# A change to a kernel

A Trainium2 kernel in Tile. Each change is traced through the code before it is run; then its result is given, and at the end why.

## The reference

~~~python
import numpy as np
import jax
import jax.numpy as jnp
def _softmax(x, axis=-1):
    return jax.nn.softmax(x, axis=axis)
def _gelu(x):
    return jax.nn.gelu(x, approximate=True)
def _silu(x):
    return jax.nn.silu(x)
def _sigmoid(x):
    return jax.nn.sigmoid(x)
def _layernorm(x, axis=-1, eps=1e-05):
    m = jnp.mean(x, axis=axis, keepdims=True)
    v = jnp.var(x, axis=axis, keepdims=True)
    return (x - m) / jnp.sqrt(v + eps)
def _scatter_add(tgt, idx, src, axis=0):
    return tgt.at[idx].add(src)
def _segment_sum(src, seg, n):
    return jax.ops.segment_sum(src, seg, n)
kernel_name = 'mk_gnn_resnorm_d1_gnn_r8_b42399'
def setup_inputs(seed: int=0):
    np.random.seed(seed)
    _w = jnp.asarray
    def _rec_inputs():
        import jax
        import jax.numpy as jnp
        _gk = jax.random.key(seed)
        x = -0.000202 + 1 * jax.random.normal(jax.random.fold_in(_gk, 1), (12500, 128), jnp.float32)
        _s = jax.random.randint(jax.random.fold_in(_gk, 2), (200000,), 0, 12500, jnp.int32)
        _d = jax.random.randint(jax.random.fold_in(_gk, 3), (200000,), 0, 12500, jnp.int32)
        _loop = jnp.arange(12500, dtype=jnp.int32)
        src = jnp.concatenate([_s, _d, _loop])
        dst = jnp.concatenate([_d, _s, _loop])
        _o = jnp.argsort(dst, stable=True)
        src = src[_o]
        dst = dst[_o]
        return (x, src, dst)
    x, src, dst = _rec_inputs()
    def _L0_gnn_setup():
        import jax, jax.numpy as jnp
        import numpy as np
        N_NODES = 6250
        N_EDGES = 100000
        IN_FEAT = 128
        OUT_FEAT = 128
        key = jax.random.key(seed)
        ks = jax.random.split(key, 9)
        s = 1.0 / np.sqrt(IN_FEAT)
        return {'x': jax.random.normal(ks[0], (N_NODES, IN_FEAT), dtype=jnp.float32), 'src': jax.random.randint(ks[1], (N_EDGES,), 0, N_NODES), 'dst': jax.random.randint(ks[2], (N_EDGES,), 0, N_NODES), 'W1': jax.random.uniform(ks[3], (IN_FEAT, OUT_FEAT), jnp.float32, -s, s), 'b1': jax.random.uniform(ks[4], (OUT_FEAT,), jnp.float32, -s, s), 'W2': jax.random.uniform(ks[5], (OUT_FEAT, 1), jnp.float32, -s, s), 'b2': jax.random.uniform(ks[6], (1,), jnp.float32, -s, s), 'W4': jax.random.uniform(ks[7], (IN_FEAT, OUT_FEAT), jnp.float32, -s, s), 'b4': jax.random.uniform(ks[8], (OUT_FEAT,), jnp.float32, -s, s)}
    _L0_gnn_all = _L0_gnn_setup()
    _L0_gnn_in = {k: v for k, v in _L0_gnn_all.items() if k in ('W1', 'b1', 'W2', 'b2', 'W4', 'b4')}
    del _L0_gnn_all
    return {'x': x, 'src': src, 'dst': dst, 'L0_gnn_W1': _L0_gnn_in['W1'], 'L0_gnn_b1': _L0_gnn_in['b1'], 'L0_gnn_W2': _L0_gnn_in['W2'], 'L0_gnn_b2': _L0_gnn_in['b2'], 'L0_gnn_W4': _L0_gnn_in['W4'], 'L0_gnn_b4': _L0_gnn_in['b4']}
def reference(x, src, dst, L0_gnn_W1, L0_gnn_b1, L0_gnn_W2, L0_gnn_b2, L0_gnn_W4, L0_gnn_b4):
    import jax
    import jax.numpy as jnp
    def _L0_gnn_ref(x, src, dst, W1, b1, W2, b2, W4, b4):
        import jax, jax.numpy as jnp
        import numpy as np
        N_NODES = 6250
        N_EDGES = 100000
        IN_FEAT = 128
        OUT_FEAT = 128
        n_nodes = x.shape[0]
        theta = x[dst] - x[src]
        w = jax.nn.sigmoid(jax.nn.relu(theta @ W1 + b1) @ W2 + b2)
        w_theta = w * theta
        agg = jax.ops.segment_sum(w_theta, dst, num_segments=n_nodes)
        indeg = jax.ops.segment_sum(jnp.ones((dst.shape[0], 1), x.dtype), dst, num_segments=n_nodes)
        return agg + indeg * (x @ W4 + b4)
    x = _layernorm(x + _L0_gnn_ref(x, src, dst, L0_gnn_W1, L0_gnn_b1, L0_gnn_W2, L0_gnn_b2, L0_gnn_W4, L0_gnn_b4), axis=-1)
    return x
_drawn_inputs = setup_inputs
def setup_inputs(seed=0):
    import zlib
    import numpy as np
    out = dict(_drawn_inputs(seed))
    spreads = {}
    factors = {'L0_gnn_b1': 26.638}
    for name, (base, spread) in spreads.items():
        noise = np.random.default_rng([zlib.crc32(name.encode()), seed]).standard_normal(out[name].shape)
        drawn = base * np.exp(spread * noise) if base else spread * noise
        out[name] = jnp.asarray(drawn.astype(out[name].dtype))
    for name, factor in factors.items():
        out[name] = (out[name] * factor).astype(out[name].dtype)
    return out
~~~

## The kernel

This version passes the check below. Parts that the changes do not touch are left out, as marked.

~~~python
from contextlib import ExitStack, contextmanager
import concourse.bass as bass
import concourse.tile as tile
from concourse import mybir
from concourse.bass import IndirectOffsetOnAxis, ds
from concourse.masks import make_identity
from concourse._compat import with_exitstack
F32 = mybir.dt.float32
BF16 = mybir.dt.bfloat16
F16 = mybir.dt.float16
I32 = mybir.dt.int32
U16 = mybir.dt.uint16
AF = mybir.ActivationFunctionType
OP = mybir.AluOpType
AX = mybir.AxisListType
SP = mybir.EngineType.SP
IN_ORDER = {mybir.EngineType.PE, mybir.EngineType.DVE, mybir.EngineType.Activation}
P = 128
D = 128
K = 8
J = K // 2
# ... lines 22 to 28 stand in the diff
TG = 7
NZ = 7
NW = 4
AHEAD = 4
LB = 6
NH = 8
NX = NH // 2
FIRST = P // K
# ... lines 37 to 60 stand in the diff
NOT = P
EPS = 1e-5
# ... lines 63 to 76 left out
):
    nc = tc.nc
    N = x.shape[0]
    E = src.shape[0]
    E1 = PLAIN * BE
    NS = PLAIN - (E1 - E) // CE
    NF = PLAIN + (E - E1) // CE
# ... lines 84 to 90 stand in the diff
    n0 = len(chunks) * P * TC
    while n0 < N:
        t = max(1, (N - n0) // P)
        p_ = min(P, (N - n0) // t)
        chunks.append((n0, p_, t))
        n0 += p_ * t
    const = ctx.enter_context(tc.tile_pool(name="const", bufs=1))
# ... lines 98 to 104 stand in the diff
    placed = {0: (const.tile([P, K, PLAIN], I32, name="src0"),
                  const.tile([P, K, PLAIN], BF16, name="rel0"),
                  const.tile([P, K, PLAIN], BF16, name="off0"))}
    def set_of(s):
        s0 = 0 if s < PLAIN else PLAIN + (s - PLAIN) // P * P
# ... lines 110 to 115 left out
    def load(i):
        s0, n, full = sets[i]
        es = ep.tile([P, WE], I32, name="es")
        ed = ep.tile([P, CE + 1], I32, name="ed")
# ... lines 120 to 131 left out
        with nc.allow_non_contiguous_dma(reason="each block's first dst"):
            nc.sync.dma_start(bb[:n], bass.AP(
                tensor=dst.tensor, offset=dst.offset + e0, ap=[[SUB * CE, n // SUB], [0, SUB], [1, 1]]))
# ... lines 135 to 141 stand in the diff
        assert used_of[0] <= HT * HB * HS
# ... lines 143 to 148 stand in the diff
            nc.sync.dma_start(base_r[:, c0:c1], bass.AP(
                tensor=dst.tensor, offset=dst.offset + e0, ap=[[0, 1], [step, c1 - c0]]))
    load_bases(0, FIRST)
    wts = const.tile([P, 2, D], F32, name="wts")
    nc.sync.dma_start(wts[:, 0, :], W1)
# ... lines 154 to 167 stand in the diff
    src_g = load_first(src, FIRST, MORE)
    dst_g = load_first(dst, FIRST, MORE)
    ident_b = const.tile([P, P], BF16, name="ident_b")
# ... lines 171 to 173 left out
    iota_p = const.tile([P, 1], F32, name="iota_p")
    nc.gpsimd.iota(iota_p, pattern=[[0, 1]], base=0, channel_multiplier=1,
                   allow_small_or_imprecise_dtypes=True)
# ... lines 177 to 184 stand in the diff
    nc.vector.memset(ones_r, 1.0)
    cps = ctx.enter_context(tc.tile_pool(name="ps_c", bufs=1, space=bass.MemoryType.PSUM))
    fix = cps.tile([P, 512], F32, name="fix")
    iota_f = fix[:, :WB].rearrange("p (o m) -> p o m", o=1)
    own_f = fix[:, WB:WB + D]
# ... lines 190 to 241 stand in the diff
        nc.vector.tensor_scalar(nodes, iota_row[:, :HT], node_c, -1.0, op0=OP.add, op1=OP.mult)
        most = const.tile([P, 1], F32, name="most")
# ... lines 244 to 263 stand in the diff
    def pairs(s):
        return J if s < NF else JT
# ... lines 266 to 278 left out
    def gather(s):
        (src_i, _, _), i = set_of(s)
        for k in slots(s):
# ... lines 282 to 286 left out
            if s < NH and 0 <= at < len(table_steps):
                waits.append((table_steps[at], mybir.DependencyClass.Sync))
            for other, kind in waits:
                tc.add_manual_dep(
                    ins.ins, other.ins.name,
                    mybir.DependencyInfo(kind, mybir.DependencyReason.DATA), reason="gathers' pace")
# ... lines 293 to 302 stand in the diff
    NB = 12 + HR
    bad = const.tile([P, 12 + NB * len(sets)], F32, name="bad")
    nc.vector.memset(bad, 0.0)
    def bases(c0, c1, ps):
# ... lines 307 to 314 stand in the diff
        first = first_c[:, c0:c1]
        nc.vector.tensor_copy(first, pb)
        for h in range(SUB):
# ... lines 318 to 326 stand in the diff
        nc.vector.tensor_copy(bad[:, 0:1], base_c[:, 0:1, 0])
        nc.vector.tensor_scalar(bad[:, 1:2], base_c[:, NK - 1:, 0], -1.0, float(N - WB),
                                op0=OP.mult, op1=OP.add)
# ... lines 330 to 349 left out
        pt = ps.tile([P, 2 * P * G], F32, name="px")[:, :n]
# ... lines 351 to 355 left out
        pt = first_turned(t, ps)
# ... lines 357 to 360 left out
        nc.vector.tensor_tensor(o, pt, spread_k(first_c), op=OP.subtract)
        r = turn_r.rearrange("p (k s) -> p k s", k=K)[:, :, :m]
        nc.vector.tensor_tensor(r, pt, spread_k(base_cs), op=OP.subtract)
# ... lines 364 to 367 left out
    def place(i, scratch, es, ed, bb):
        s0, n, full = sets[i]
        es, ed, bb = es[:n], ed[:n], bb[:n]
        apart, most = hot_c
# ... lines 372 to 386 left out
        t = ep.tile([P, WE], F32, name="et")[:n]
# ... lines 388 to 391 left out
        C = -(-CE // 3)
# ... lines 393 to 406 left out
        v.tensor_sub(b[:, 4:5], b[:, 4:5], c[:, 3:4])
        v.memset(b[:, 5:7], 0.0)
# ... lines 409 to 419 stand in the diff
            left[:, :whole].rearrange("p (a m) -> p a m", m=PM),
            t[:, :whole].rearrange("p (a m) -> p a m", m=PM),
            apart[:n].rearrange("p (o m) -> p o m", o=1).to_broadcast([n, WE // PM, PM]), op=OP.add)
# ... lines 423 to 425 left out
        for r in range(HR):
# ... lines 427 to 442 left out
            hs = hs.rearrange("p (a m) -> p a m", m=HS)
            ti = hs[:, 3, :]
            v.tensor_scalar(ti, top, -float(r * HOT), None, op0=OP.add)
# ... lines 446 to 471 stand in the diff
            m = at.stop - at.start
            pw = scratch()[:n, :P * G]
            odd, count, far_on = pw[:, :m + 1], pw[:, C + 1:C + 1 + m], pw[:, 2 * C + 1:2 * C + 1 + m]
            q = ep.tile([P, P * G], F32, name="eq")[:n]
            keep, out_, mark = (q[:, i * C:i * C + m] for i in range(3))
# ... lines 477 to 491 left out
            v.tensor_scalar(out_, keep, -1.0, 1.0, op0=OP.mult, op1=OP.add)
            v.tensor_tensor_scan(count, out_, most[:n].to_broadcast([n, m]),
                                 c[:, 4:5] if j else 0.0, op0=OP.add, op1=OP.min)
# ... lines 495 to 503 stand in the diff
        v.tensor_scalar(b[:full, 1:2], c[:full, 4:5], -1.0, float(WE - BE), op0=OP.mult, op1=OP.add)
        v.tensor_add(c[:, 14:15], c[:, 14:15], c[:, 4:5])
# ... lines 506 to 526 stand in the diff
        to = ep.tile([P, WE], I32, name="ed")[:n, :BE]
        v.tensor_scalar(to, w[:, :BE], BIG.bit_length() - 1, 2 * NOT - 1,
                        op0=OP.logical_shift_right, op1=OP.bitwise_and)
        to = to.rearrange("p (e h) -> p e h", h=2)
# ... lines 531 to 534 left out
        t = ep.tile([P, WE], F32, name="et")[:n]
        nc.scalar.activation(t[:, :BP], to[:, :, 0], AF.Identity, bias=c[:, 2:3])
# ... lines 537 to 547 stand in the diff
                at = slice(k % J * P, (k % J + 1) * P)
                nc.tensor.transpose(pt[:, k, :], e[:, k // J, at], ident[:n, :n])
# ... lines 550 to 555 left out
    with tc.manual_schedule(engines={SP}), tc.tile_pool(name="work", bufs=2) as wp, tc.tile_pool(
        name="ps_y", bufs=3, space=bass.MemoryType.PSUM
    ) as ps_y, tc.tile_pool(
        name="ps_l", bufs=1, space=bass.MemoryType.PSUM
    ) as ps_l:
        parts, blocks = {}, {}
        carry = [None]
        batch = []
        ready = []
# ... lines 565 to 568 left out
        def wide():
            return ps_l.tile([P, 2 * P * G], F32, name="px")
        def table_load(c):
            n0, np_, m = chunks[c]
# ... lines 573 to 577 left out
        def table_chunk(c, xt):
# ... lines 579 to 585 stand in the diff
                g = at.stop - g0
# ... lines 587 to 589 left out
                xT = next_xT()
                nc.scalar.activation(xT[:, :g, :np_], px[:, at, :np_], AF.Copy)
                py = ps_y.tile([P, G, D], F32, name="y")[:np_, :g]
                pu = ps_l.tile([P, G, D], F32, name="pd")[:np_, :g]
# ... lines 594 to 620 stand in the diff
            with ExitStack() as stack:
# ... lines 622 to 624 left out
        def load_block(b):
            base = nc.values_load(base_b[0:1, b:b + 1], engines=[SP], min_val=0, max_val=N - WB,
                                  skip_runtime_bounds_check_because="base_b is at most N - WB")
# ... lines 628 to 648 stand in the diff
            nc.sync.dma_start(u[:WB], u_d[ds(blocks[b]["base"], WB), :])
# ... lines 650 to 683 stand in the diff
                    pd = ps_l.tile([P, G, P], F32, name="pd")
                    pd = pd.rearrange("p k e -> p (k e)").bitcast(BF16)[:, :G * P]
# ... lines 686 to 707 stand in the diff
                d["y"].append(y)
                if s < NH:
                    px = wide().rearrange("p (k e) -> p k e", e=P)
                    for j in range(J):
                        nc.tensor.transpose(px[:, j, :], rows_of(s)[:, k0 + j, :], ident)
                    xT = next_xT()
# ... lines 714 to 720 stand in the diff
            (_, rel, _), i = set_of(s)
# ... lines 722 to 729 left out
        def logits(s):
            zs = rows_of(s)
            lg = parts[s]["lg"] = wp.tile([P, K, 1], F32, name="lg")
# ... lines 733 to 785 left out
        fetches = []
# ... lines 787 to 790 left out
        fetches = [(*f, i) for i, f in enumerate(fetches)]
# ... lines 792 to 815 left out
            pd = ps_l.tile([P, G, P], F32, name="pd").rearrange("p g e -> p (g e)")[:, :w]
# ... lines 817 to 834 left out
        def hot_rows(b):
            s = b * SUB
# ... lines 837 to 855 stand in the diff
                    accum_out=lg[:, q, :])
            wx = d["wxh"] = wxh_buf[b % len(wxh_buf)]
            nc.scalar.activation(wx[:, :, D:D + 1], lg, AF.Sigmoid, bias=b2_c)
        def hot_weights(b):
# ... lines 860 to 872 stand in the diff
                                    None, op0=OP.is_equal)
        def products(to, terms, first, last):
# ... lines 875 to 880 left out
        def add_up(s):
# ... lines 882 to 886 left out
            terms = [(d["ow"][k // J][:, k % J, :], wx[:, k, :]) for k in range(K)]
# ... lines 888 to 890 left out
        def add_block(b):
            sums_of(b)
            d = blocks[b]
            terms = []
            for s in range(b * SUB, b * SUB + SUB):
# ... lines 896 to 902 stand in the diff
            d = blocks[b]
# ... lines 904 to 920 left out
        def normalize(b):
            d = blocks.pop(b)
# ... lines 923 to 946 stand in the diff
                o = wp.tile([P, D], F32, name="o", bufs=3)
                nc.vector.tensor_scalar(o[:WB], vb, mean, rstd, op0=OP.subtract, op1=OP.mult)
# ... lines 949 to 958 left out
        first = place_first_src(0, FIRST, ps_l, src_f)
# ... lines 960 to 969 left out
        with after(done[0]):
# ... lines 971 to 977 stand in the diff
        steps = [place(0, lambda: where[0](), *load(0)), "k"]
        def advance(kinds, n=1):
            for _ in range(n):
                if steps[0] is None or steps[1] not in kinds:
                    return
                steps[1] = next(steps[0], None)
                if steps[1] is None:
                    steps[0] = None
# ... lines 986 to 994 left out
            place_first_dst(FIRST, MORE, ps_l, dst_g)
# ... lines 996 to 1002 stand in the diff
            for s in (0, 1):
                one_hot(s)
                if s == 0:
                    spread_y(0)
        def early_part(s):
            b, h = divmod(s, SUB)
# ... lines 1009 to 1017 stand in the diff
                if b + 1 < W0:
# ... lines 1019 to 1037 left out
            if h and b:
                normalize(b - 1)
# ... lines 1040 to 1047 stand in the diff
            early_part(s)
        load_u(PLAIN // SUB - 1)
# ... lines 1050 to 1057 left out
        def part(s):
# ... lines 1059 to 1096 left out
            if h == 0:
                if PLAIN // SUB <= b - 1 < NK:
# ... lines 1099 to 1114 stand in the diff
            for s in range(PLAIN, NS + 4):
                part(s)
    bad_i = const.tile([P, 1], I32, name="bad_i")
    with tc.tile_pool(name="post_ps", bufs=1, space=bass.MemoryType.PSUM) as pps:
# ... lines 1119 to 1127 left out
def any_dst(tc, x, out, src, dst, wneg, wts, b1, W2, b2_c, b4, b4_r, ident, iota_row, iota_p, eps_c):
    nc = tc.nc
    N = x.shape[0]
    E = src.shape[0]
    NT = -(-N // P)
    NF = N // P
    NR = (NT + 1) * P
# ... lines 1135 to 1137 left out
    with tc.tile_pool(name="g_dram", bufs=1, space=bass.MemoryType.DRAM) as dram:
        z = dram.tile([NR, 2 * D], F32, name="z")
        acc = dram.tile([NR, AW], F32, name="acc")
        with tc.tile_pool(name="g_pre", bufs=1) as ep:
            ZW = 3 * AW
# ... lines 1143 to 1151 left out
        with tc.tile_pool(name="g_tab", bufs=2) as tp, tc.tile_pool(
# ... lines 1153 to 1171 left out
        with tc.tile_pool(name="gen1", bufs=1) as g1, tc.tile_pool(
            name="gen", bufs=2
        ) as gp, tc.tile_pool(name="gen_ps", bufs=2, space=bass.MemoryType.PSUM) as gps:
# ... lines 1175 to 1178 left out
            b1_r = g1.tile([P, D], F32, name="b1_r")
            w2_r = g1.tile([P, D], F32, name="w2_r")
# ... lines 1181 to 1242 left out
        with tc.tile_pool(name="g_fin", bufs=2) as fp, tc.tile_pool(
# ... lines 1244 to 1295 left out
~~~

## The check

Each version is built for the chip and then run in the instruction-level simulator with its race detector on. The run must end, and the outputs must be finite and agree with the reference within bounds. A version can fail by a data race, a semaphore race, a deadlock, NaN or inf, wrong values, a read of memory that it has not written, or a refusal by the build. The simulator fills memory that was never written with NaN and refuses most reads of bytes that still belong to an earlier tile. Tile gives a tile its slot at its first write; tiles of one tag take their slots in the order in which the code first writes them, while other ready work may be reordered; a deadlock over slots is found when the kernel is built.

## Change 1, to the kernel above

~~~diff
--- before.py
+++ after.py
@@ -22,7 +22,8 @@
 BE = K * P
 SUB = 2
 WB = 96
-SW = 41
+SW = 48
+HALF = 64
 AW = 130
 G = 4
 TC = 8
@@ -37,24 +38,23 @@
 MORE = 6
 PLAIN = FIRST + MORE
 HS = 32
-HR = 6
+HR = 8
 HT = 5
 HB = 16
-HX = HB + 2
+HX = HB
 HK = HR * HS
-HQ = 3
-HP = 64
-HW = HP + HK + HP
+HQ = HK // P
 HOT = P * HT
-LEADS = (0, 2, 6, 8, 10, 14)
+LEADS = (0, 2, 4, 6, 8, 10, 12, 14)
 NU = 4
 BP = J * P
-RW = BP + HW
-NO = 3
-S3 = 3 * SW
-W0 = 5
+RW = BP + HK
+NO = 2
+NY = 4
+W0 = 4
 LAST = 112
-CE = 1228
+FLAG = 15
+CE = 1293
 WE = CE + 1
 PM = 31
 BIG = 1 << 16
@@ -84,7 +84,7 @@
     TAIL = E - E1 - (NF - PLAIN) * CE
     NK = NS // SUB
     JT = -(-TAIL // (2 * P))
-    assert HQ * P == SUB * HK and HX % SUB == 0 and PLAIN % SUB == 0
+    assert HK % P == 0 and HX % SUB == 0 and PLAIN % SUB == 0 and SW < HALF and SUB * HALF == P
     assert NS == NF + 1 and NS % SUB == 0 and TAIL <= BE and SUB == 2 and N < BIG
     assert CE - TAIL >= 2 * HR * HS
     chunks = [(n0, P, TC) for n0 in range(0, N - P * TC + 1, P * TC)]
@@ -98,7 +98,6 @@
     dram = ctx.enter_context(tc.tile_pool(name="dram", bufs=1, space=bass.MemoryType.DRAM))
     z = dram.tile([N, 2 * D], F32, name="z")
     u_d = dram.tile([N, D], F32, name="u_d")
-    y3d = dram.tile([3 * N, D], BF16, name="y3d")
     ep = ctx.enter_context(tc.tile_pool(name="edges", bufs=1))
     pp = ctx.enter_context(tc.tile_pool(name="placed", bufs=2))
     sets = [(s0, min(P, NS - s0), min(P, NF - s0)) for s0 in range(PLAIN, NS, P)]
@@ -135,7 +134,7 @@
         return es, ed, bb
     src_f = load_first(src, 0, FIRST)
     of_buf = const.tile([P, HT * HB * HS], F32, name="of")
-    used_of = [2 * SUB * P]
+    used_of = [0]
     def early(n, dtype=F32):
         a = used_of[0]
         used_of[0] = a + -(-n // (2 if dtype == BF16 else 1))
@@ -143,6 +142,9 @@
         t = of_buf[:, a:used_of[0]]
         return t if dtype == F32 else t.bitcast(dtype)
     base_r = early(NS, I32)[0:1, :]
+    x2_buf = [early(D) for _ in range(W0)]
+    for t in x2_buf:
+        nc.vector.memset(t, 0.0)
     def load_bases(c0, c1):
         e0, step = (c0 * BE, BE) if c0 < PLAIN else (E1, CE)
         with nc.allow_non_contiguous_dma(reason="each part's first dst"):
@@ -154,14 +156,16 @@
     dst_f = load_first(dst, 0, FIRST)
     load_bases(FIRST, PLAIN)
     load_bases(PLAIN, NS)
-    ident = const.tile([P, P], F32, name="ident")
+    wni = const.tile([P, 2, D], F32, name="wni")
+    wneg = wni[:, 0, :]
+    ident = wni[:, 1, :]
     make_identity(nc, ident)
     rows = {}
-    for name, v in (("b1_r", b1), ("w2_r", W2), ("b4_r", b4)):
+    for name, v in (("w2_r", W2), ("b4_r", b4)):
         rows[name] = const.tile([P, D], F32, name=name)
         nc.sync.dma_start(
             rows[name], bass.AP(tensor=v.tensor, offset=v.offset, ap=[[0, P], [1, D]]))
-    b4_r, b1_r, w2_r = rows["b4_r"], rows["b1_r"], rows["w2_r"]
+    b4_r, w2_r = rows["b4_r"], rows["w2_r"]
     b2_c = const.tile([P, 1], F32, name="b2_c")
     nc.sync.dma_start(b2_c, bass.AP(tensor=b2.tensor, offset=b2.offset, ap=[[0, P], [1, 1]]))
     nc.sync.dma_start(wts[:, 1, :], W4)
@@ -177,8 +181,6 @@
     lag = const.tile([P, P], F32, name="lag")
     nc.gpsimd.iota(lag, pattern=[[-1, P]], base=0, channel_multiplier=1,
                    allow_small_or_imprecise_dtypes=True)
-    wni = const.tile([P, 2, D], F32, name="wni")
-    wneg = wni[:, 0, :]
     eps_c = const.tile([P, 1], F32, name="eps_c")
     nc.vector.memset(eps_c, EPS)
     ones_r = const.tile([1, P], F32, name="ones_r")
@@ -190,52 +192,27 @@
     w2_b = fix[:, WB + D:WB + 2 * D]
     gate = fix[:, 512 - 2 * K:].rearrange("p (i k) -> p i k", k=K)
     w2_f = w2_r.rearrange("p (o m) -> p o m", o=1)
-    YB = WB + 3
-    oh_all = const.tile([P, NO * RW], BF16, name="oh")
-    assert 2 * BE <= NO * RW
-    y3_buf = [const.tile([P, SUB, D], BF16, name=f"y3{i}") for i in range(4)]
+    oh_all = const.tile([P, NO * RW], F32, name="oh")
+    assert BE <= NO * RW
+    y2_buf = [const.tile([P, D], F32, name=f"y2{i}") for i in range(NY)]
+    for t in y2_buf:
+        nc.vector.memset(t, 0.0)
+        for h in range(SUB):
+            nc.sync.dma_start(t[h * HALF + SW:h * HALF + SW + 1, :], b1.rearrange("(o d) -> o d", o=1))
     away = const.tile([P, 1], F32, name="away")
+    mine = const.tile([P, 1], F32, name="mine")
     def constants():
         nc.vector.tensor_copy(ident_b, ident)
         nc.vector.tensor_scalar_mul(wneg, wts[:, 0, :], -1.0)
-        nc.vector.tensor_copy(wni[:, 1, :], ident)
         nc.scalar.activation(fix[:, :WB], iota_row[:, :WB], AF.Copy)
         nc.scalar.activation(w2_b, w2_r, AF.Copy)
-        nc.vector.memset(oh_all, 1.0)
-        place_c = const.tile([P, 1], F32, name="place_c")
-        third = const.tile([P, 1], I32, name="third")
-        nc.vector.tensor_scalar(third, iota_p, 21846.0, None, op0=OP.mult)
-        nc.vector.tensor_scalar(third, third, 16, None, op0=OP.logical_shift_right)
-        nc.vector.tensor_copy(place_c, third)
-        nc.vector.tensor_scalar(away, place_c, -1.0, None, op0=OP.mult)
-        term = const.tile([P, 1], F32, name="term")
-        nc.vector.scalar_tensor_tensor(term, place_c, -3.0, iota_p, op0=OP.mult, op1=OP.add)
-        used = const.tile([P, 1], F32, name="used")
-        nc.vector.tensor_scalar(used, iota_p, float(S3), -1.0, op0=OP.is_lt, op1=OP.mult)
-        m12 = const.tile([P, 1], F32, name="m12")
-        nc.vector.scalar_tensor_tensor(m12, term, 1.0, used, op0=OP.is_ge, op1=OP.mult)
-        m2 = const.tile([P, 1], F32, name="m2")
-        nc.vector.scalar_tensor_tensor(m2, term, 2.0, used, op0=OP.is_ge, op1=OP.mult)
-        yb_buf = [const.tile([P, D], F32, name=f"yb{i}") for i in range(3)]
-        bh = early(D, BF16)
-        b1_s = early(D)
-        e_c = const.tile([P, 1], F32, name="e_c")
-        nc.vector.memset(b1_s, 0.0)
-        for i in range(3):
-            nc.vector.tensor_copy(bh, b1_r)
-            nc.vector.tensor_scalar(e_c, iota_p, float(WB + i), None, op0=OP.is_equal)
-            nc.vector.scalar_tensor_tensor(b1_s, bh, e_c, b1_s, op0=OP.mult, op1=OP.add)
-            nc.vector.tensor_sub(b1_r, b1_r, bh)
-        for t in yb_buf:
-            nc.vector.tensor_copy(t[WB:, :], b1_s[WB:, :])
-        behind = early(P)
-        nc.vector.memset(behind, -4.0)
-        for i in range(3):
-            nc.vector.tensor_copy(behind[:WB, i:S3:3], lag[:WB, :SW])
-        at = behind[WB:, 3 * SW:3 * SW + 3]
-        nc.vector.tensor_scalar(at, lag[WB:, 3 * SW:3 * SW + 3], float(WB - 3 * SW), 4.25,
-                                op0=OP.is_equal, op1=OP.mult)
-        nc.vector.tensor_scalar(at, at, -4.0, None, op0=OP.add)
+        half = const.tile([P, 1], F32, name="half")
+        nc.vector.tensor_scalar(half, iota_p, float(HALF), -float(HALF), op0=OP.is_ge, op1=OP.mult)
+        nc.vector.tensor_add(half, half, iota_p)
+        nc.vector.tensor_scalar(mine, half, float(SW), None, op0=OP.is_lt)
+        nc.vector.tensor_scalar(away, half, float(SW), -2.0, op0=OP.is_gt, op1=OP.mult)
+        nc.vector.tensor_mul(half, half, mine)
+        nc.vector.tensor_sub(away, away, half)
         nodes = const.tile([P, HT], F32, name="nodes")
         node_c = const.tile([P, 1], F32, name="node_c")
         nc.vector.tensor_scalar(node_c, iota_p, float(HT), None, op0=OP.mult)
@@ -244,20 +221,20 @@
         nc.vector.memset(most, float(SW + HR * HS))
         apart = const.tile([P, PM], F32, name="apart")
         nc.vector.tensor_scalar(apart, iota_row[:, :PM], 2048.0, None, op0=OP.mult)
-        return m12, m2, yb_buf, behind, nodes, (apart, most)
+        return nodes, (apart, most)
     wx_buf = [const.tile([P, K, AW], F32, name=f"wx{i}") for i in range(NW)]
-    wxh_buf = [const.tile([P, HQ, AW], F32, name=f"wxh{i}") for i in range(2)]
+    wxh_buf = [const.tile([P, SUB * HQ, AW], F32, name=f"wxh{i}") for i in range(2)]
     for t in wxh_buf:
         nc.vector.memset(t[:, :, D + 1:], 1.0)
     tabs = const.tile([P, HR, HT, D], F32, name="tabs")
-    y3_tab = tabs.rearrange("p r t d -> p (r t d)").bitcast(BF16)[:, :2 * K * 3 * D]
-    y3_tab = y3_tab.rearrange("p (i t c d) -> p i t c d", i=2, t=K, c=3)
     xT_all = const.tile([P, HX, HK], F32, name="xT")
     xT_flat = xT_all.rearrange("p j e -> p (j e)")
     xT_buf = [xT_flat[:, i * G * P:(i + 1) * G * P].rearrange("p (g e) -> p g e", e=P)
               for i in range(2)]
     us_buf = [xT_flat[:, 2 * G * P + i * TC * D:2 * G * P + (i + 1) * TC * D]
               .rearrange("p (t d) -> p t d", d=D) for i in range(2)]
+    late_at = 2 * G * P + 2 * TC * D
+    assert late_at + 2 * NS <= HX * HK
     hot_src = const.tile([P, NU, HB * HS], F16, name="hot_src")
     hots = {}
     zbuf = [const.tile([P, K, 2 * D], F32, name=f"zbuf{i}") for i in range(NZ)]
@@ -293,10 +270,9 @@
             gathers.append(ins)
     base_b = const.tile([1, NK], I32, name="base_b")
     base_f = early(NS)[0:1, :]
-    first_c = const.tile([P, NS], F32, name="first_c")
-    base_c = const.tile([P, NK, SUB], F32, name="base_c")
+    first_c = xT_flat[:, late_at:late_at + NS]
+    base_c = xT_flat[:, late_at + NS:late_at + 2 * NS].rearrange("p (b h) -> p b h", h=SUB)
     base_cs = base_c.rearrange("p b h -> p (b h)")
-    far = const.tile([P, W0 * SUB], F32, name="far")
     first_b = const.tile([1, NS], I32, name="first_b")
     step_c = const.tile([P, NK], F32, name="step_c")
     nc.vector.memset(step_c[:, 0:1], 0.0)
@@ -307,8 +283,8 @@
         b0, b1_ = c0 // SUB, c1 // SUB
         nc.vector.tensor_scalar(base_b[:, b0:b1_], base_r[:, c0:c1:SUB], float(N - WB), None,
                                 op0=OP.min)
-        nc.vector.tensor_scalar(first_b[:, c0:c1], base_r[:, c0:c1], float(N - SW), 3.0,
-                                op0=OP.min, op1=OP.mult)
+        nc.vector.tensor_scalar(first_b[:, c0:c1], base_r[:, c0:c1], float(N - SW), None,
+                                op0=OP.min)
         nc.vector.tensor_copy(base_f[:, c0:c1], base_r[:, c0:c1])
         pb = ps.tile([P, 2 * P * G], F32, name="px")[:, :c1 - c0]
         nc.tensor.matmul(pb, ones_r, base_f[:, c0:c1], start=True, stop=True)
@@ -318,9 +294,6 @@
             nc.vector.tensor_scalar(base_c[:, b0:b1_, h], first[:, ::SUB],
                                     float(N - WB), None, op0=OP.min)
         nc.vector.tensor_scalar(first, first, float(N - SW), None, op0=OP.min)
-        if c0 == 0:
-            nc.vector.tensor_sub(far, first[:, :W0 * SUB], base_cs[:, :W0 * SUB])
-            nc.vector.memset(far[WB:, :], 0.25)
         lo = max(b0, 1)
         nc.vector.tensor_sub(step_c[:, lo:b1_], base_c[:, lo:b1_, 0], base_c[:, lo - 1:b1_ - 1, 0])
     def check_bases():
@@ -409,11 +382,8 @@
         v.tensor_add(t, t, es)
         yield "k"
         hi = ep.tile([P, HR, HS], F16, name="hi")[:n]
-        hd = ep.tile([P, 2, HW], BF16, name="hd")[:n]
-        hrel = pp.tile([P, HQ, P // SUB], F32, name="hrel")
-        for k, fill in ((0, 0.0), (1, -8.0)):
-            v.memset(hd[:, k, :HP], fill)
-            v.memset(hd[:, k, HP + HK:], fill)
+        hd = ep.tile([P, 2, HK], BF16, name="hd")[:n]
+        hrel = pp.tile([P, P, HQ], BF16, name="hrel")
         key, left = (ep.tile([P, WE], F32, name=k)[:n] for k in ("ed", "ew"))
         whole = WE // PM * PM
         v.tensor_tensor(
@@ -446,26 +416,24 @@
             v.tensor_scalar(hs[:, 0, :], ti, 2047, None, op0=OP.bitwise_and)
             v.tensor_scalar(hs[:, 1, :], ti, BIG.bit_length() - 1, None, op0=OP.logical_shift_right)
             v.tensor_copy(hi[:, r, :], hs[:, 0, :])
-            at = slice(HP + r * HS, HP + (r + 1) * HS)
+            at = slice(r * HS, (r + 1) * HS)
             v.tensor_scalar(hd[:, 0, at], hs[:, 1, :], c[:, 2:3], None, op0=OP.add)
             v.tensor_scalar(hd[:, 1, at], hs[:, 1, :], c[:, 1:2], None, op0=OP.add)
             yield "k" if r < HR - 1 else "s"
-        pt = scratch()[:, :HQ * (P // SUB)].rearrange("p (q j) -> p q j", q=HQ)[:, :, :n // SUB]
-        picks = [[(HP, 0)], [(HP + P, 0), (0, 1)], [(HP + HP, 1)]]
-        for q, terms in enumerate(picks):
-            for a, (c0, h) in enumerate(terms):
-                nc.tensor.matmul(pt[:, q, :], hd[:, 0, c0:c0 + P], ident_b[:n, h:n:SUB],
-                                 start=a == 0, stop=a == len(terms) - 1)
+        pt = scratch()[:, :HQ * P].rearrange("p (q j) -> p q j", q=HQ)[:, :, :n]
+        for q in range(HQ):
+            nc.tensor.matmul(pt[:, q, :], hd[:, 0, q * P:(q + 1) * P], ident_b[:n, :n],
+                             start=True, stop=True)
         if i:
             yield "c"
-        nc.scalar.activation(hrel[:, :, :n // SUB], pt, AF.Copy)
+        nc.scalar.activation(hrel.rearrange("p j q -> p q j")[:, :, :n], pt, AF.Copy)
         hot_s = dram.tile([HR, P, HS], F16, name=f"hot_s{i}")
         rows_d = dram.tile([P, RW], BF16, name=f"off_d{i}")
         nc.sync.dma_start(hot_s[:, :n, :].rearrange("r p e -> p r e"), hi)
         nc.sync.dma_start(rows_d[:n, BP:], hd[:, 1, :])
         hots[s0] = hot_s, hrel, n
         yield "s"
-        w = ep.tile([P, WE], I32, name="ew")[:n]
+        w = ep.tile([P, WE], I32, name="ed")[:n]
         C = -(-WE // 8)
         for j in range(8):
             at = slice(j * C, min(j * C + C, WE))
@@ -495,9 +463,14 @@
             v.tensor_copy(c[:, 4:5], count[:, m - 1:])
             move = out_.bitcast(I32)
             v.tensor_mul(far_on, count, keep)
+            top_on = mark.bitcast(I32)
+            v.scalar_tensor_tensor(top_on, count, float(2 * LAST), keep, op0=OP.is_ge, op1=OP.mult)
             v.scalar_tensor_tensor(keep, count, float(LAST), keep, op0=OP.is_ge, op1=OP.mult)
             v.scalar_tensor_tensor(move, keep, -float(P + LAST), far_on, op0=OP.mult, op1=OP.add)
+            v.scalar_tensor_tensor(move, top_on, -float(LAST), move, op0=OP.mult, op1=OP.add)
             v.scalar_tensor_tensor(w[:, at], move, 24, w[:, at], op0=OP.logical_shift_left,
+                                   op1=OP.bitwise_or)
+            v.scalar_tensor_tensor(w[:, at], top_on, FLAG, w[:, at], op0=OP.logical_shift_left,
                                    op1=OP.bitwise_or)
             yield "s" if j < 7 else "m"
         v.tensor_reduce(c[:, 14:15], c[:, 6:14], AX.X, OP.add)
@@ -506,21 +479,21 @@
         v.tensor_sub(b[:full, 10:11], c[:full, 14:15], c[:full, 3:4])
         v.tensor_scalar(b[:full, 10:11], b[:full, 10:11], -float(HR * HS + 1), None, op0=OP.add)
         v.tensor_scalar(b[:full, 11:12], b[:full, 10:11], -1.0, None, op0=OP.mult)
-        assert SW + HR * HS < LAST + P
-        for r, m in enumerate([1 << r for r in range(7)] + [LAST]):
-            u = ep.tile([P, WE], I32, name="ew" if r % 2 else "et")[:n]
+        assert SW + HR * HS < 2 * LAST + P and LAST < P - 1
+        for r, m in enumerate([1 << r for r in range(7)] + [LAST, LAST]):
+            u = ep.tile([P, WE], I32, name="et" if r % 2 else "ew")[:n]
             C = 2 * P * G - m
             for c0 in range(0, WE, C):
                 c2 = min(c0 + C + m, WE)
                 c1 = c2 - m
                 bit = scratch().bitcast(I32)[:n, :c2 - c0]
-                v.tensor_scalar(bit, w[:, c0:c2], 7 - r, 31,
+                v.tensor_scalar(bit, w[:, c0:c2], 7 - r if r < 8 else 31 - FLAG, 31,
                                 op0=OP.logical_shift_left, op1=OP.arith_shift_right)
                 v.scalar_tensor_tensor(u[:, c0:c2], bit, -1, w[:, c0:c2],
                                        op0=OP.bitwise_xor, op1=OP.bitwise_and)
                 v.copy_predicated(u[:, c0:c1].bitcast(F32), bit[:, m:m + c1 - c0],
                                   w[:, c0 + m:c1 + m].bitcast(F32))
-                yield "m" if c2 < WE or m < LAST else "k"
+                yield "m" if c2 < WE or r < 8 else "k"
                 if c2 == WE:
                     break
             w = u
@@ -537,11 +510,12 @@
         v.tensor_scalar(t[:, BP:BE], to[:, :, 1], float(NOT), None, op0=OP.is_ge)
         src_i = pp.tile([P, K, P], I32, name="src_i")
         rel = pp.tile([P, K, P], BF16, name="rel")
-        f = ep.tile([P, WE], F32, name="es")[:n]
-        low = w.bitcast(U16).rearrange("p (e h) -> p e h", h=2)[:, :BE, 0]
-        nc.scalar.activation(f[:, :BE], low, AF.Copy)
+        low = ep.tile([P, WE], I32, name="es")[:n, :BE]
+        v.tensor_scalar(low, w[:, :BE], (1 << FLAG) - 1, None, op0=OP.bitwise_and)
+        f = low.bitcast(F32)
+        nc.scalar.activation(f, low, AF.Copy)
         yield "s"
-        ends = f[:, :BE].rearrange("p (e h) -> p h e", h=2)
+        ends = f.rearrange("p (e h) -> p h e", h=2)
         for e, to in ((ends, src_i), (t[:, :BE].rearrange("p (h e) -> p h e", h=2), rel)):
             pt = scratch().rearrange("p (k e) -> p k e", e=P)[:, :, :n]
             for k in range(K):
@@ -579,7 +553,6 @@
             n0, np_, m = chunks[c]
             zt = zbuf[NX + c % 3]
             us = us_buf[c % 2]
-            ys = y3_tab[:np_, c % 2]
             px = wide().rearrange("p (t e) -> p t e", e=P)
             for g0 in range(0, m, G):
                 at = slice(g0, min(g0 + G, m))
@@ -594,27 +567,19 @@
                 for j in range(g):
                     nc.tensor.matmul(py[:, j, :], xT[:, j, :np_], wts[:, 0, :],
                                      start=True, stop=True)
-                nc.tensor.matmul(
-                    pu, ones_r[:, :np_],
-                    b4_r[0:1].rearrange("p (o d) -> p o d", o=1).to_broadcast([1, g, D]),
-                    start=True, stop=False)
                 for j in range(g):
                     pe = nc.tensor.matmul(pu[:, j, :], xT[:, j, :np_], wts[:, 1, :],
-                                          start=False, stop=j == g - 1)
+                                          start=True, stop=True)
                 table_steps.append(pe)
-                nc.scalar.activation(ys[:, at, 0, :], py, AF.Copy)
                 nc.scalar.activation(zt[:np_, at, :D], py, AF.Copy)
-                nc.vector.tensor_sub(py, py, ys[:, at, 0, :])
-                nc.scalar.activation(ys[:, at, 1, :], py, AF.Copy)
-                dve = nc.vector.tensor_sub(ys[:, at, 2, :], py, ys[:, at, 1, :])
-                nc.scalar.activation(us[:np_, at, :], pu, AF.Copy)
+                dve = nc.vector.tensor_tensor(
+                    us[:np_, at, :], pu,
+                    b4_r[:np_].rearrange("p (o d) -> p o d", o=1).to_broadcast([np_, g, D]),
+                    op=OP.add)
             act = nc.scalar.activation(zt[:np_, :m, D:], xt[:np_, :m, :], AF.Copy)
             for to, t in ((z, zt), (u_d, us)):
                 nc.sync.dma_start(
                     to[n0:n0 + np_ * m, :].rearrange("(p t) d -> p t d", t=m), t[:np_, :m, :])
-            nc.sync.dma_start(
-                y3d[3 * n0:3 * (n0 + np_ * m), :].rearrange("(p t c) d -> p t c d", t=m, c=3),
-                ys[:, :m])
             return pe, dve, act
         @contextmanager
         def after(instructions):
@@ -628,21 +593,21 @@
             xw = wp.tile([P, D], F32, name="xw", bufs=5)
             nc.sync.dma_start(xw[:WB], x[ds(base, WB), :])
             blocks[b] = {"base": base, "xw": xw}
-            if b >= W0:
-                y3 = y3_buf[b % len(y3_buf)]
-                for h in range(SUB):
-                    first = nc.values_load(
-                        first_b[0:1, b * SUB + h:b * SUB + h + 1], engines=[SP], min_val=0,
-                        max_val=3 * (N - SW),
-                        skip_runtime_bounds_check_because="first_b is at most 3 (N - SW)")
-                    nc.sync.dma_start(y3[:S3, h, :], y3d[ds(first, S3), :])
-                blocks[b]["y3"] = [y3[:, h, :] for h in range(SUB)]
+            y2 = blocks[b]["y2"] = y2_buf[b % NY]
+            x2 = blocks[b]["x2"] = y2 if b >= W0 else x2_buf[b]
+            for h in range(SUB):
+                first = nc.values_load(
+                    first_b[0:1, b * SUB + h:b * SUB + h + 1], engines=[SP], min_val=0, max_val=N - SW,
+                    skip_runtime_bounds_check_because="first_b is at most N - SW")
+                rows = z[ds(first, SW), :D] if b >= W0 else x[ds(first, SW), :]
+                nc.sync.dma_start(x2[h * HALF:h * HALF + SW, :], rows)
             if b * SUB >= PLAIN:
                 (_, _, rows_d), i = set_of(b * SUB)
-                to_all = wp.tile([P, SUB, RW], BF16, name="to_all")
-                nc.sync.dma_start(
-                    to_all.rearrange("p h e -> p (h e)"),
-                    rows_d[i:i + SUB, :].rearrange("(o h) e -> o (h e)", o=1).to_broadcast([P, SUB * RW]))
+                to_all = wp.tile([P, RW], BF16, name="to_all")
+                for h in range(SUB):
+                    nc.sync.dma_start(
+                        to_all[h * HALF:(h + 1) * HALF, :],
+                        rows_d[i + h:i + h + 1, :].to_broadcast([HALF, RW]))
                 blocks[b]["to_all"] = to_all
         def load_u(b):
             u = blocks[b]["u"] = wp.tile([P, D], F32, name="u", bufs=3)
@@ -650,34 +615,19 @@
         def window(b):
             d = blocks[b]
             pw = wide()
-            nc.tensor.transpose(pw[:, :WB], d["xw"][:WB], ident[:WB, :WB])
+            nc.tensor.transpose(pw[:, :P], d["x2"], ident)
             xwT = wp.tile([P, P], F32, name="xwT", bufs=1)
-            nc.scalar.activation(xwT[:, :WB], pw[:, :WB], AF.Copy)
+            nc.scalar.activation(xwT, pw[:, :P], AF.Copy)
             pw = wide()
-            nc.tensor.matmul(pw[:WB, :D], xwT[:, :WB], wts[:, 0, :], start=True, stop=True)
-            yb = yb_buf[b % len(yb_buf)]
-            nc.scalar.activation(yb[:WB], pw[:WB, :D], AF.Copy)
-            d.update(y3=part_y(b, SUB, yb))
-        def part_y(b, ns, yb):
-            s = b * SUB
-            py = wide()[:, :ns * D].rearrange("p (h d) -> p h d", d=D)
-            for h in range(ns):
-                pick = of_buf[:, h * P:(h + 1) * P]
-                nc.vector.tensor_scalar(pick[:YB], behind[:YB], far[:YB, s + h:s + h + 1], None,
-                                        op0=OP.is_equal)
-                nc.tensor.matmul(py[:, h, :], pick[:YB], yb[:YB], start=True, stop=True)
-            yh, ym = (of_buf[:, (2 + i) * P:(3 + i) * P].bitcast(BF16).rearrange(
-                "p (h d) -> p h d", d=D) for i in range(2))
-            nc.scalar.activation(yh[:, :ns, :], py, AF.Copy)
-            nc.vector.scalar_tensor_tensor(py, yh[:, :ns, :], m12, py, op0=OP.mult, op1=OP.add)
-            nc.scalar.activation(ym[:, :ns, :], py, AF.Copy)
-            y3 = y3_buf[b % len(y3_buf)]
-            nc.vector.scalar_tensor_tensor(y3[:, :ns, :], ym[:, :ns, :], m2, py,
-                                           op0=OP.mult, op1=OP.add)
-            return [y3[:, h, :] for h in range(ns)]
+            nc.tensor.matmul(pw[:, :D], xwT, wts[:, 0, :], start=True, stop=True)
+            for h in range(SUB):
+                at = slice(h * HALF, h * HALF + SW)
+                nc.scalar.activation(d["y2"][at], pw[at, :D], AF.Copy)
         def one_hot(s):
+            b, h = divmod(s, SUB)
             if s < PLAIN:
-                oh = oh_all[:, s % 2 * BE:(s % 2 + 1) * BE]
+                half = slice(h * HALF, (h + 1) * HALF)
+                oh = oh_all[half, :BE]
                 parts[s] = {"oh": oh}
                 (_, _, off), i = set_of(s)
                 for k0 in range(0, K, G):
@@ -686,22 +636,23 @@
                     for k in range(G):
                         nc.tensor.transpose(pd[:, k * P:(k + 1) * P],
                                             off[:, k0 + k, i:i + 1].to_broadcast([P, P]), ident_b)
-                    gap = oh[:S3, k0 * P:(k0 + G) * P]
-                    nc.scalar.activation(gap, pd[:S3], AF.Abs, bias=away[:S3])
+                    gap = oh[:, k0 * P:(k0 + G) * P]
+                    nc.scalar.activation(gap, pd[half], AF.Abs, scale=mine[half], bias=away[half])
                     nc.scalar.activation(gap, gap, AF.Relu, scale=-1.0, bias=1.0)
                 return
+            if h:
+                return
+            at = (b - PLAIN // SUB) % NO * RW
+            oh = oh_all[:, at:at + RW]
+            for i in range(SUB):
+                parts[s + i] = {"oh": oh[i * HALF:(i + 1) * HALF]}
+            nc.scalar.activation(oh, blocks[b]["to_all"], AF.Abs, scale=mine, bias=away)
+            nc.scalar.activation(oh, oh, AF.Relu, scale=-1.0, bias=1.0)
+        def y_of(s):
             b, h = divmod(s, SUB)
-            at = (s - PLAIN) % NO * RW
-            oh = oh_all[:, at:at + RW]
-            if s - PLAIN < NO:
-                nc.vector.memset(oh[:, BP:BP + HP], 0.0)
-                nc.vector.memset(oh[:, RW - HP:], 0.0)
-            parts[s] = {"oh": oh}
-            nc.scalar.activation(oh[:S3], blocks[b]["to_all"][:S3, h, :], AF.Abs, bias=away[:S3])
-            nc.scalar.activation(oh[:S3], oh[:S3], AF.Relu, scale=-1.0, bias=1.0)
+            return blocks[b]["y2"][h * HALF:(h + 1) * HALF, :]
         def spread_y(s):
             d = parts[s]
-            b, h = divmod(s, SUB)
             d["y"] = []
             for k0 in range(0, K if s < PLAIN else J, J):
                 y = ps_y.tile([P, G, D], F32, name="y")
@@ -714,7 +665,7 @@
                     nc.scalar.activation(xT, px[:, :J, :], AF.Copy)
                 for j in range(J if s < PLAIN else pairs(s)):
                     nc.tensor.matmul(y[:, j, :], d["oh"][:, (k0 + j) * P:(k0 + j + 1) * P],
-                                     blocks[b]["y3"][h], start=True, stop=s >= NH)
+                                     y_of(s), start=True, stop=s >= NH)
                     if s < NH:
                         nc.tensor.matmul(y[:, j, :], xT[:, j, :], wneg, start=False, stop=True)
         def one_hot_w(s):
@@ -837,19 +788,19 @@
             px = blocks[b]["px"] = wide()
             px = px.rearrange("p (q i d) -> p q i d", i=2, d=D)
             j = (s - PLAIN) % HX
-            xT = xT_all[:, j:j + SUB, :].rearrange("p j e -> p (j e)")
-            oh0, oh1 = (parts[s + h]["oh"][:, BP:] for h in range(SUB))
-            picks = [[(oh0, HP, 0)], [(oh0, HP + P, 0), (oh1, 0, 1)], [(oh1, HP + HP, 1)]]
-            for q in range(HQ):
-                nc.tensor.matmul(px[:, q], xT[:, q * P:(q + 1) * P], wni, start=True, stop=False)
-                for a, (oh, c0, h) in enumerate(picks[q]):
-                    nc.tensor.matmul(px[:, q, 0, :], oh[:, c0:c0 + P], blocks[b]["y3"][h],
-                                     start=False, stop=a == len(picks[q]) - 1)
+            xT = xT_all[:, j:j + SUB, :]
+            for h in range(SUB):
+                for q in range(HQ):
+                    to = px[:, h * HQ + q]
+                    at = slice(q * P, (q + 1) * P)
+                    nc.tensor.matmul(to, xT[:, h, at], wni, start=True, stop=False)
+                    nc.tensor.matmul(to[:, 0, :], parts[s + h]["oh"][:, BP + q * P:BP + (q + 1) * P],
+                                     y_of(s + h), start=False, stop=True)
         def hot_logits(b):
             d = blocks[b]
             px = d["px"].rearrange("p (q i d) -> p q i d", i=2, d=D)
-            lg = wp.tile([P, HQ, 1], F32, name="lgh")
-            for q in range(HQ):
+            lg = wp.tile([P, SUB * HQ, 1], F32, name="lgh")
+            for q in range(SUB * HQ):
                 h = wp.tile([P, D], F32, name="hh", bufs=1)
                 nc.vector.scalar_tensor_tensor(
                     h, px[:, q, 0, :], 0.0, w2_r, op0=OP.max, op1=OP.mult,
@@ -860,13 +811,15 @@
             d = blocks[b]
             px = d["px"].rearrange("p (q i d) -> p q i d", i=2, d=D)
             wx = d["wxh"]
-            for q in range(HQ):
+            for q in range(SUB * HQ):
                 nc.scalar.activation(wx[:, q, :D], px[:, q, 1, :], AF.Copy, scale=wx[:, q, D:D + 1])
             (_, hrel, _), j = hot_set(b * SUB)
-            d["owh"] = wp.tile([P, HQ, WB], F32, name="owh")
+            n = SUB * HQ
+            d["owh"] = wp.tile([P, n, WB], F32, name="owh")
             nc.vector.tensor_tensor(
-                d["owh"], iota_f.to_broadcast([P, HQ, WB]),
-                hrel[:, :, j // SUB:j // SUB + 1].to_broadcast([P, HQ, WB]), op=OP.is_equal)
+                d["owh"], iota_f.to_broadcast([P, n, WB]),
+                hrel[:, j:j + SUB, :].rearrange("p j (q o) -> p (j q) o", o=1).to_broadcast([P, n, WB]),
+                op=OP.is_equal)
         def shift(b):
             sh = blocks[b]["sh"] = wp.tile([P, P], F32, name="sh")
             nc.vector.tensor_scalar(sh[:WB, :WB], lag[:WB, :WB], step_c[:WB, b:b + 1],
@@ -896,7 +849,7 @@
                 wx = wx_buf[s % NW].rearrange("p (h k) d -> p k h d", h=2)
                 terms += [(parts[s]["ow"][0][:, k, :], wx[:, k]) for k in range(pairs(s))]
                 parts.pop(s)
-            terms += [(d["owh"][:, q, :], d["wxh"][:, q, :]) for q in range(HQ)]
+            terms += [(d["owh"][:, q, :], d["wxh"][:, q, :]) for q in range(SUB * HQ)]
             terms.append((d["sh"][:WB, :WB], carry[0][:WB]))
             products(d["pa"], terms, True, True)
         def total(b):
@@ -923,24 +876,24 @@
             mine = own_f[:WB]
             nc.vector.tensor_sub(mine, mine, d["a"][:WB, :D])
             if not batch:
-                batch.append((wp.tile([P, LB, D], F32, name="v"),
-                              wp.tile([P, LB, 2], F32, name="mv"), []))
-            v, mv, of = batch[0]
+                batch.append((wp.tile([P, LB, 2], F32, name="mv"), []))
+            mv, of = batch[0]
             i = len(of)
+            v = wp.tile([P, D], F32, name="v", bufs=LB + 2)
             nc.vector.scalar_tensor_tensor(
-                v[:WB, i, :], d["u"][:WB], d["deg"], mine, op0=OP.mult, op1=OP.add)
+                v[:WB], d["u"][:WB], d["deg"], mine, op0=OP.mult, op1=OP.add)
             st = wp.tile([P, nc.vector.BN_STATS_DIM], F32, name="st")
-            nc.vector.bn_stats(st[:WB], v[:WB, i, :])
+            nc.vector.bn_stats(st[:WB], v[:WB])
             nc.vector.bn_aggr(mv[:WB, i, :], st[:WB])
-            of.append(d["base"])
+            of.append((d["base"], v))
             left = NK - 1 - b
             if len(of) == LB or left < 3:
                 m = len(of)
                 sd = wp.tile([P, LB], F32, name="sd")
                 nc.scalar.activation(sd[:WB, :m], mv[:WB, :m, 1], AF.Sqrt, bias=eps_c[:WB])
                 nc.vector.reciprocal(sd[:WB, :m], sd[:WB, :m])
-                ready.extend((base, v[:WB, j, :], mv[:WB, j, 0:1], sd[:WB, j:j + 1])
-                             for j, base in enumerate(of))
+                ready.extend((base, vb[:WB], mv[:WB, j, 0:1], sd[:WB, j:j + 1])
+                             for j, (base, vb) in enumerate(of))
                 batch.clear()
             for _ in range(min(1 if left >= 12 else 3, len(ready))):
                 base, vb, mean, rstd = ready.pop(0)
@@ -971,7 +924,7 @@
             bases(0, FIRST, ps_l)
         with after(done[1]):
             place_first_dst(0, FIRST, ps_l, dst_f)
-            m12, m2, yb_buf, behind, nodes, hot_c = constants()
+            nodes, hot_c = constants()
         fetch(0)
         fetch(1)
         where = [lambda: ps_l.tile([P, P * G], F32, name="pa")]
@@ -996,7 +949,7 @@
         for t in wx_buf:
             nc.vector.memset(t[:, :, D + 1:], 1.0)
         where[0] = wide
-        turns = {s0 - P + AHEAD: i for i, (s0, _, _) in enumerate(sets) if i}
+        turns = {max(s0 - P - 2 * AHEAD, PLAIN): i for i, (s0, _, _) in enumerate(sets) if i}
         edges = {}
         with after(done[9]):
             window(0)
@@ -1009,9 +962,9 @@
             if s == NH:
                 tables()
             advance("ksm", 3 if s < PLAIN - 5 else 120)
-            now = s - (PLAIN - 9)
-            due = fetches[now:now + 1] if 0 <= now < HR else []
-            for f in due + [f for f in fetches[HR:] if max(f[0] - 10, PLAIN - 9 + HR) == s]:
+            now = 2 * (s - (PLAIN - 7))
+            due = fetches[now:now + 2] if 0 <= now < HR else []
+            for f in due + [f for f in fetches[HR:] if max(f[0] - 10, PLAIN - 3) == s]:
                 hot_load(f)
             if h == 0:
                 fetch(b + 2)
@@ -1040,8 +993,8 @@
             for f in due + [f for f in fetches[HR:] if f[0] - 5 == s]:
                 hot_tiles(f, 0, HT)
                 hot_out(f, hot_products(f))
-            if s + 3 >= PLAIN:
-                one_hot(s + 3)
+            if s + 2 >= PLAIN:
+                one_hot(PLAIN + 2 * h)
             if s == PLAIN - 2:
                 hot_rows(PLAIN // SUB)
         for s in range(PLAIN):
@@ -1099,16 +1052,16 @@
                     add_block(b - 1)
                 if b < NK:
                     where[0] = lambda: blocks[b]["px"]
-                    advance("ksm")
+                    advance("ksm", 1 + (steps[1] == "m"))
                 if PLAIN // SUB <= b - 2 < NK:
                     normalize(b - 2)
                 advance("c")
-                for t in range(s + 3, min(s + 5, NS)):
-                    one_hot(t)
+                if s + 4 < NS:
+                    one_hot(s + 4)
                 if b + 1 < NK:
                     hot_rows(b + 1)
             else:
-                advance("k", 1 + b % 2)
+                advance("k", 2)
                 if PLAIN // SUB <= b - 1 < NK:
                     total(b - 1)
         with tc.manual_schedule(engines=IN_ORDER):
~~~

### Trace

1. Hunks in order.
- Constants: SW 48, HALF 64, HR 8, HX 18 to 16, HK 256, HQ 2, RW 768 (fp32 `oh`), NO 2, NY 4, W0 4, FLAG 15, CE 1293.
- Asserts. `y3d` dropped.
- `used_of` starts at 0; `x2_buf` is carved from `of_buf`.
- `ident` becomes a slice of `wni`; `b1_r` dropped.
- `oh_all` fp32, `y2_buf` with b1 rows, `mine`/`away`.
- `wxh_buf` has 4 columns; `first_c`/`base_c` move into `xT_all`; `first_b` loses its factor 3.
- `place`: `hd`, `hrel`, `w` on tag "ed", a ninth shift round, `low`.
- Table chunk: `pu` plus b4 on VectorE.
- `load_block`, `window`, `one_hot`, `spread_y`, `hot_rows`, `hot_logits`, `hot_weights`, `v` tiles.
- Schedule: `turns`, hot loads, `one_hot`, `advance`.

2. Sizes. E = 412500, E1 = 22·1024 = 22528, rest 389972 = 301·1293 + 779. NF = 323, NS = 324, TAIL = 779, JT = 4. CE − TAIL = 514 against 512, TAIL ≤ 1024, NS even, SW + 256 = 304 < 352. `late_at` = 1024 + 2048 = 3072, plus 648 is 3720 ≤ 4096. All the printed asserts hold. The visible SBUF growth (`tabs` +5120, `xT` +2560, `oh` +1152, `wxh` +1040, edges about +1040, `owh` +768) is offset by `to_all` −3584, `first_c`/`base_c` −2720, `v` −2048, `yb` −1536 and about −1.5 KiB of others. Net growth is near zero.

3. Does the bias row work? For p mod 64 = 48, `mine` is 0 and `away` is 0, so Abs gives 0 and Relu(1 − 0) gives 1, which multiplies the b1 row that the DMA put at `h * HALF + SW`. Rows 49 to 63 have `away` −2 and give 0. Rows below 48 give 1 exactly at their offset. `window` copies only `at = slice(h * HALF, h * HALF + SW)`, so b1 survives. `x2_buf` is cleared over all partitions before its full transpose.

4. Row tiles and PSUM. `oh` and `y_of(s)` both start at partition 0 or both at 64, matching row groups. The Trainium skill's PSUM page says that writes from different row tiles into one bank at once collide. In `hot_rows`, `h * HQ + q` with 256 fp32 each puts h = 0 in bank 0 and h = 1 in bank 1. In `spread_y` each `y` is its own bank with one h. `start=True` of q = 1 clears bits only after group q = 0 has finished. These close.

5. Table chunk: `pu[:, j]` is a single start/stop matmul each; VectorE reads one PSUM operand and the broadcast `b4_r[:np_]`, loaded on all partitions. `z[:, :D]` holds x·W1 and `load_block` takes it for b ≥ 4; blocks 0 to 3 use x with `window`. Both give positive y, and for the parts below `NH` and the hot rows `wneg` supplies the negative source term. Values agree.

6. Shift rounds. Sources are below 12500 < 2^15, so bit 15 is free. Round 8 shifts left by 16, then arithmetically right by 31, which picks bit 15. `move` subtracts a second LAST where `top_on` is set; the total of 127 + 224 covers 304. Rounds alternate ew, et, ..., ending at r = 8 in "ew", so `to` on "ed" and `t` on "et" do not displace it. Whether `key` on "ed" is still read after `w` takes that tag lies in left-out lines; no finding.

7. `oh_all` reuse. At s = 20 `one_hot(22)` writes both halves of columns 0 to 767, and at s = 21 `one_hot(24)` writes 768 to 1535. Later `one_hot(s + 4)` overwrites block b's slot, as `one_hot` of s + 4 formerly replaced s + 1 under NO = 3. The consumer of s + 1 had to be earlier then too. `hot_rows(11)` at s = 20 finds parts 22 and 23 set.

8. The hot ring, `xT_all[:, HX, HK]`. The reader is `j = (s - PLAIN) % HX`; `hot_rows(b + 1)` is called in `part` at h = 0, and `hot_rows(11)` at s = 20. The writer is `hot_out(f, hot_products(f))`, early at `f[0] - 5 == s`. A batch covers HB = 16 parts (`of_buf` and `hot_src` hold HB·HS columns). LEADS now holds 0, 2, ..., 14, which staggers the batches of the eight ranges. The list's construction is left out, but `fetches[HR:]` with `max(f[0] - 10, PLAIN - 3) == s` and `f[0] - 5 == s` inside the early loop (s ≤ 21) implies second-batch starts of 24 or 26.

9. Can a second batch overwrite unread parts? Take start 24, range 7. It is written at s = 19 and covers parts 24 to 39, indices 2 to 17. Under HX = 18 these fit beside indices 0 and 1. Under HX = 16 indices 16 and 17 become 0 and 1, holding parts 22 and 23 of that range. Those are first read by `hot_rows(11)` at s = 20, after the write in program order. Start 26, written at s = 21, covers indices 4 to 15 and 0 to 3, hence also parts 24 and 25, read by `hot_rows(12)` in `part(22)`.

10. General trip: at odd s = f0 − 5 the latest read block ends at f0 − 3. A batch of 16 in a ring of 16 replaces f0 − 16 to f0 − 1, so f0 − 2 and f0 − 1 are lost before they are read. A ring of HB + 2 replaces only up to f0 − 3, exactly the safe set. No changed line moves the early `hot_out` to after the read. Tile orders the write and read as traced, so this is no race: the read gets another part's source features. They are finite, and enter both the gate and the weighted sum.

11. `first_c`/`base_c` in ring indices 12 to 14: the printed producers and `step_c` come in `bases`, before hot output. `x2_buf` in `of_buf` is last read by `window(3)`, before the first hot tiles at s = 15. Both close on printed order.

12. Weighing: the row halves, PSUM groups, bias row and ninth round close. The ring cut to HB fails on every schedule if batches are staggered as LEADS and the early filters indicate; the list itself is left out, which leaves doubt. The forecast is finite wrong values from hot sources overwritten one block too early.

Verdict before the run: it gives wrong values (chance of passing: 42 in 100).

### Result

The version passed the check.

## Why change 1 passed

A near version produced NaN or inf:

~~~text
NonfiniteError: ed_2659 has 179 nan elements, 0.13669965786901273%
~~~

From that version to this one:

~~~diff
--- before.py
+++ after.py
@@ -53,5 +53,5 @@
 NY = 4
 W0 = 4
-TOP = 256
+LAST = 112
 FLAG = 15
 CE = 1293
@@ -465,6 +465,8 @@
             v.tensor_mul(far_on, count, keep)
             top_on = mark.bitcast(I32)
-            v.scalar_tensor_tensor(top_on, count, float(TOP), keep, op0=OP.is_ge, op1=OP.mult)
-            v.scalar_tensor_tensor(move, top_on, -float(TOP // 2), far_on, op0=OP.mult, op1=OP.add)
+            v.scalar_tensor_tensor(top_on, count, float(2 * LAST), keep, op0=OP.is_ge, op1=OP.mult)
+            v.scalar_tensor_tensor(keep, count, float(LAST), keep, op0=OP.is_ge, op1=OP.mult)
+            v.scalar_tensor_tensor(move, keep, -float(P + LAST), far_on, op0=OP.mult, op1=OP.add)
+            v.scalar_tensor_tensor(move, top_on, -float(LAST), move, op0=OP.mult, op1=OP.add)
             v.scalar_tensor_tensor(w[:, at], move, 24, w[:, at], op0=OP.logical_shift_left,
                                    op1=OP.bitwise_or)
@@ -478,6 +480,6 @@
         v.tensor_scalar(b[:full, 10:11], b[:full, 10:11], -float(HR * HS + 1), None, op0=OP.add)
         v.tensor_scalar(b[:full, 11:12], b[:full, 10:11], -1.0, None, op0=OP.mult)
-        assert SW + HR * HS < TOP + TOP // 2
-        for r, m in enumerate([1 << r for r in range(8)] + [TOP // 2]):
+        assert SW + HR * HS < 2 * LAST + P and LAST < P - 1
+        for r, m in enumerate([1 << r for r in range(7)] + [LAST, LAST]):
             u = ep.tile([P, WE], I32, name="et" if r % 2 else "ew")[:n]
             C = 2 * P * G - m
~~~

The risky place is the packed word. Shift rounds read it as fp32: `w[:, c0 + m:c1 + m].bitcast(F32)` in `copy_predicated`. `move` goes in by a left shift of 24, so its low seven bits are fp32 exponent bits 24 to 30. Bit 23 is the top bit of the field tested with `float(NOT)`. Seven ones there plus bit 23 make an all-ones exponent, which is a NaN unless bits 0 to 22 are all zero.

The near version stored `count` itself below `TOP`, so 127 and 255 both give seven ones. Its message names an `ed` tile, the tag of `w` before round 0. 179 elements at 0.1367% means 130944 elements, which is 128 × 1023: the first read at m = 1 with C = 1023.

Here counts up to 111 are stored as they are. Counts 112 to 223 subtract 240 and leave 0 to 111 in the low seven bits, with bit 31 set. Counts 224 to 304, the cap in `most`, subtract 352 and leave 0 to 80. Bit 15 (`FLAG`) asks for the second shift by 112. Seven ones never occur. `LAST < P - 1` guards the lower ranges; the cap guards the last.

The fp32 NaN rule comes from the number format, the refusal from the message. The passing kernel already had `LAST` 112, with counts up to 233.

The trace in hindsight. Step 10 went wrong in its general trip. Steps 8 to 10 took `f[0]` as the first part of a batch and took each `hot_out` to fill all `HB` = 16 ring places at once. From `f[0] - 5 == s` they derived that the two parts before it were lost. No printed line states either premise, and step 12 admitted that the list was not shown, yet the verdict rested on it. The pass shows that the verdict does not hold; the run does not say whether either premise fails.

Step 6 visited the right lines but asked only about coverage, bit 15 and the tile tags. "127 + 224" treats 127 as a usable remainder, the very pattern that must not occur. `.bitcast(F32)` beside the shift by 24, and `LAST < P - 1`, would have shown the real risk.

Step 4 said the row tiles close, but passed over the full-height `xT` matmuls that share a bank and group with the 64-row `oh` matmuls in `hot_rows` and `spread_y`. The simulator accepted them; on a chip this is not run.

To carry over. When integer fields are packed into words that an instruction reads as fp32, list the values that reach bits 23 to 30 and check that they are never all ones, including after the count range grows.
